# A change to a kernel

A Trainium2 kernel in raw Bass. Each change is traced through the code before it is run; then its result is given, and at the end why.

## The inputs

The reference program's inputs, by name, type and shape:

~~~text
x: float32 [2, 1024, 256]
ctx_1024: float32 [2, 64, 256]
L0_attn_W_in: float32 [256, 64]
L0_attn_b_in: float32 [64]
L0_attn_W_gate: float32 [256, 256]
L0_attn_b_gate: float32 [256]
L0_attn_W_out: float32 [256, 256]
L0_attn_b_out: float32 [256]
L0_attn_A: float32 [64, 64]
L0_attn_Bm: float32 [64, 64]
L0_attn_C: float32 [256, 64]
L0_attn_D: float32 [256, 64]
L0_xattn_Wq: float32 [256, 256]
L0_xattn_bq: float32 [256]
L0_xattn_Wk: float32 [256, 256]
L0_xattn_bk: float32 [256]
L0_xattn_Wv: float32 [256, 256]
L0_xattn_bv: float32 [256]
L0_xattn_Wo: float32 [256, 256]
L0_xattn_bo: float32 [256]
L0_ffn_Wr: float32 [256, 8]
L0_ffn_br: float32 [8]
L0_ffn_W_up: float32 [4, 256, 682]
L0_ffn_b_up: float32 [4, 682]
L0_ffn_W_down: float32 [8, 682, 256]
L0_ffn_b_down: float32 [8, 256]
~~~

## The kernel

This version passes the check below. Parts that the changes do not touch are left out, as marked.

~~~python
from contextlib import ExitStack
import concourse.bass as bass
from concourse import mybir
def decoder_block(
    nc, x, ctx, w_in, b_in, w_gate, b_gate, w_out, b_out, a_mat, b_mat, c_mat, d_mat,
    wq, bq, wk, bk, wv, bv, wo, bo, wr, br, w_up, b_up, w_down, b_down, out,
):
    F32, F32R, BF16 = mybir.dt.float32, mybir.dt.float32r, mybir.dt.bfloat16
    F16 = mybir.dt.float16
    I32, U32 = mybir.dt.int32, mybir.dt.uint32
    ALU, ACT, AX = mybir.AluOpType, mybir.ActivationFunctionType, mybir.AxisListType
    B, T, D = x.shape
    P = 128
    KC = D // P
    TOK = B * T
    L = 8
    CH = T // L
    NT = TOK // P
    NB = 4
    BLK = TOK // NB
    TPB = BLK // P
    NS = w_in.shape[1]
    SE = ctx.shape[1]
    DK = 16
    HD = D // DK
    PR = HD // 2
    E = wr.shape[1]
    TOP = TOK // E
    NG = w_up.shape[0]
# ... lines 30 to 32 left out
    FP = FC * P
    FR = F - (FC - 1) * P
    assert 3 * FR + 2 == P
    RW = D + E
# ... lines 37 to 46 left out
    SOFTMAX_AT = (slice(0, NT - TPB), slice(NT - TPB, NT))
    es = ExitStack()
    with es:
# ... lines 50 to 54 left out
        def place(name, shape, dt, at=None):
# ... lines 56 to 59 left out
            if at is None:
                at = top[0]
# ... lines 62 to 68 left out
        ident = place("ident", [P, P], F32)
# ... lines 70 to 110 left out
        br_all = place("br_all", [P, E], F32)
# ... lines 112 to 120 left out
        lgt = place("lgt", [P, NT, E], F32)
        X = place("X", [P, NT, RW], F32)
# ... lines 123 to 189 left out
        idx = place("idx", [P, NT], I32)
        XG = place("XG", [P, NT, RW], F32)
        FTH = place("FTH", [P, 4, KC, TOP], F32R, offset_of["X"])
        FTL = place("FTL", [P, 4, KC, TOP], F32R, end_of["FTH"])
# ... lines 194 to 200 left out
        WUH = place("WUH", [P, 2, KC, FP], F32R)
        WUL = place("WUL", [P, 2, KC, FP], F32R)
# ... lines 203 to 237 left out
        gt = place("gt", [P, E, NT], BF16)
# ... lines 239 to 251 left out
        bank = [es.enter_context(nc.psum_tensor(f"bank{k}", [P, 512], F32)) for k in range(8)]
# ... lines 253 to 255 left out
        def sem(name):
            return es.enter_context(nc.semaphore(name))
# ... lines 258 to 261 left out
        def batch_of(g, later):
            t = g - LAG["lg"] - later
            return t // TPB if 0 <= t < NT and t % TPB == TPB - 1 else None
# ... lines 265 to 275 left out
        def product(name, k):
            turn_of[name] = (k, uses[k])
            uses[k] += 1
# ... lines 279 to 330 left out
        for g in UNITS:
            n = block_of(g, "x1t")
            if n is not None:
# ... lines 334 to 342 left out
            for half in range(2):
                if live(g, "sc"):
                    t = g - LAG["sc"]
                    product(("sc", t // TPB, 2 * (t % TPB) + half), 4 + half)
# ... lines 347 to 353 stand in the diff
                    product(("nmt", block_of(g, "nmt")), 0)
                if half == 0 and live(g, "pv"):
                    product(("pv", g - LAG["pv"]), 7)
            for c in range(KC):
                if block_of(g - c, "q") is not None:
# ... lines 359 to 372 left out
        product("idx", 7)
        FPAIRS = FC // 2
        expert_steps = [("gt", 0)]
        for e in range(E):
# ... lines 377 to 379 left out
            if 0 < e < E - 1:
                expert_steps.append(("gt", e + 1))
            expert_steps.append(("up", e, 1))
            if e == 0:
                expert_steps.append(("gt", 1))
            expert_steps.append(("up", e, 2))
        expert_steps.append(("dn", E - 1))
        UP_BANKS = (0, 1, 2, 7)
# ... lines 388 to 393 stand in the diff
                for h in range(2):
                    product(step + (h,), 3 + h)
        for q in range(NT // 2):
            product(("sum", q), (5, 6, 0, 1, 2, 7)[q % 6])
        def bank_of(name):
            return bank[turn_of[name][0]]
        def wait_filled(eng, name):
            k, u = turn_of[name]
            eng.wait_ge(filled[k], u + 1)
        def wait_moved(eng, name):
            k, u = turn_of[name]
            eng.wait_ge(moved[k], u + 1)
# ... lines 406 to 409 left out
        def phase2_over(eng):
            wait_moved(eng, ("lgt", NB - 1))
        def sem_filled(name):
            return filled[turn_of[name][0]]
        def sem_moved(name):
            return moved[turn_of[name][0]]
# ... lines 416 to 418 left out
        x_in = [sem(f"x_in{n}") for n in range(NB)]
# ... lines 420 to 422 left out
        kv_in, bias1_in, bias2_in = sem("kv_in"), sem("bias1_in"), sem("bias2_in")
# ... lines 424 to 447 left out
        lm_made, ex_made, s2_made, routed_made = [
            sem(n) for n in ("lm_made", "ex_made", "s2_made", "routed_made")]
        routed_out, summed_out = sem("routed_out"), sem("summed_out")
        cand_made, cnt_act, rest_made = sem("cand_made"), sem("cnt_act"), sem("rest_made")
# ... lines 452 to 457 stand in the diff
        wu_hi, wu_lo_pool, wu_lo_dve = sem("wu_hi"), sem("wu_lo_pool"), sem("wu_lo_dve")
        wd_hi, wd_lo, wd_lo_dve = sem("wd_hi"), sem("wd_lo"), sem("wd_lo_dve")
        fth_made = sem("fth_made")
        mid_made, mh_made = sem("mid_made"), sem("mh_made")
# ... lines 462 to 477 left out
        def _(sp):
# ... lines 479 to 487 left out
            with nc.allow_non_contiguous_dma(reason="short bias columns"):
# ... lines 489 to 496 left out
                sp.dma_start(bv_all[:], bv.rearrange("(a n) -> a n", a=1).to_broadcast([P, D])).then_inc(kv_in, 16)
# ... lines 498 to 500 left out
            with nc.allow_non_contiguous_dma(reason="short bias columns"):
                sp.dma_start(bo_all[:], bo.rearrange("(a n) -> a n", a=1).to_broadcast([P, D]))\
                    .then_inc(bias2_in, 16)
                sp.dma_start(br_all[:], br.rearrange("(a n) -> a n", a=1).to_broadcast([P, E]))\
                    .then_inc(bias2_in, 16)
                sp.dma_start(wr_s[:, :, 0:E], wr.rearrange("(c p) n -> p c n", p=P)).then_inc(bias2_in, 16)
                full = (FC - 1) * P
                for g in range(NG):
                    sp.dma_start(b_up_c[:, g, 0:FC - 1], b_up[g, 0:full].rearrange("(c p) -> p c", p=P))\
                        .then_inc(bias2_in, 16)
                for k in range(3):
                    sp.dma_start(b_up_c[FR * k:FR * k + FR, :, FC - 1], b_up[:, full:F].rearrange("g p -> p g"))\
                        .then_inc(bias2_in, 16)
# ... lines 514 to 598 left out
        def _(pool):
# ... lines 600 to 608 left out
            pool.tensor_copy(mx_s[NS:P, NS:P], ident[NS:P, NS:P]).then_inc(mx_made, 1)
# ... lines 610 to 662 left out
            for c in range(KC):
                wait_moved(pool, ("kt", c))
                for b in range(B):
                    pool.tensor_tensor(
                        KM[:, b, c], kt_s[:, c, b * SE:(b + 1) * SE].unsqueeze(1).to_broadcast([P, HD // KC, SE]),
                        mask_hi3[:].unsqueeze(2).to_broadcast([P, HD // KC, SE]), ALU.mult).then_inc(km_made, 1)
# ... lines 669 to 671 left out
            pool.tensor_tensor(kl_s[:], kf_s[:], kh_s[:].bitcast(F32), ALU.subtract).then_inc(kl_made, 1)
            pool.wait_ge(kl_made, 1)
            def scale(k, width=1, shifted=True):
                at = slice(k, k + width)
                pool.wait_ge(ln_var, k + width)
                link(pool.tensor_scalar(var_eps[:, at].unsqueeze(2), mean_var[:, at, 1:2], EPS, None, ALU.add))
                pool.tensor_tensor(rstd[:, at], var_eps[:, at], neg_half[:, 0:width], ALU.pow).then_inc(ln_pool, 1)
# ... lines 679 to 683 left out
            for g in UNITS:
# ... lines 685 to 687 left out
                if n is not None:
                    if n == 0:
                        pool.wait_ge(bias2_in, 16 * (6 + NG))
# ... lines 691 to 694 left out
                if live(g, "z2"):
# ... lines 696 to 698 left out
                    if t < BY_POOL:
                        pool.tensor_scalar(X[:, t, 0:D], X[:, t, 0:D], mean_var[:, k, 0:1], rstd[:, k:k + 1],
                                           ALU.subtract, ALU.mult).then_inc(ln2_out, 1)
# ... lines 702 to 707 left out
            def down_low(e):
# ... lines 709 to 713 left out
                pool.tensor_tensor(WDL[:, e % 3, 0:FC - 1], WDR[:, e % 2, 0:FC - 1],
                                   WDH[:, e % 3, 0:FC - 1].bitcast(F32), ALU.subtract)
                pool.wait_ge(wd_masked, e + 1)
                pool.tensor_tensor(WDL[:, e % 3, FC - 1], last, WDH[:, e % 3, FC - 1].bitcast(F32), ALU.add)\
# ... lines 718 to 721 left out
            down_low(1)
            wait_moved(pool, "idx")
            pool.wait_ge(routed_out, 16 * B)
            pool.wait_ge(summed_out, 16 * B)
# ... lines 726 to 732 stand in the diff
                    pool.wait_ge(scattered[e - 1], 32)
                for h in range(2):
                    wait_moved(pool, ("dn", e, h))
                    pool.indirect_dma_start(
                        summed, bass.IndirectOffsetOnAxis(ap=idx[:, 2 * e + h:2 * e + h + 1].bitcast(U32), axis=0),
                        OUT[:, (2 * e + h) % 4, :], None, compute_op=ALU.add).then_inc(scattered[e], 16)
                if e + 3 < LOW_BY_DVE:
                    down_low(e + 3)
                if e == 2:
                    pool.iota(row_id[:], pattern=[[1, NT], [NT, P]], base=0, channel_multiplier=0).then_inc(rows_ready, 1)
                    pool.tensor_copy(own_row[:], idx[:, NT - 2:NT]).then_inc(rows_ready, 1)
                    pool.tensor_copy(ident_r[:], ident[:]).then_inc(rows_ready, 1)
            def lower_half(q):
                pool.wait_ge(yh_made, q + 1)
                pool.tensor_tensor(YL[:, q], Y[:, 2 * (BY_PE + q):2 * (BY_PE + q) + 2, :].rearrange("p t d -> p (t d)"),
                                   YH[:, q].bitcast(F32), ALU.subtract).then_inc(yl_made, 1)
# ... lines 749 to 755 left out
        def _(act):
# ... lines 757 to 764 left out
            def whole(w, src, arrived):
                act.wait_ge(arrived, 16)
                act.activation(w[0][:], src[:], ACT.Copy).then_inc(w_hi, 1)
            whole(WIN, win_s, win_in)
            def x_high(n):
                for c in range(KC):
                    wait_filled(act, ("xt", n, c))
                    act.activation(XH[:, n, c], bank_of(("xt", n, c))[:], ACT.Copy).then_inc(xh_made, 1)
            x_high(0)
            for n in range(NB):
# ... lines 775 to 779 left out
                act.activation(HU[NS:P, n * BLK:(n + 1) * BLK], bank_of(("u", n))[NS:P, :], ACT.Identity,
                               bias=b_in_c[NS:P, :]).then_inc(sem_moved(("u", n)), 1)
                m = POWERS[n]
                wait_filled(act, ("tw", m))
                act.activation(TW[:, n + 1, :], bank[5][0:NS, 0:NS], ACT.Copy).then_inc(moved[5], 1)
# ... lines 785 to 787 left out
            def gate_out(g):
                n, c = g // 2, g % 2
                wait_filled(act, ("gate", g))
                act.activation(G[:, n, c], bank_of(("gate", g))[:], ACT.Sigmoid,
                               bias=b_gate_c[:, c:c + 1]).then_inc(sem_moved(("gate", g)), 1)
            for i in range(L):
                if POWER_AT.get(i, 256) < 256:
                    m = POWER_AT[i]
                    wait_filled(act, ("tw", m))
                    act.activation(TW[:, 4 + i, :], bank[5][0:NS, 0:NS], ACT.Copy).then_inc(moved[5], 1)
                if i == 0:
                    act.wait_ge(bias1_in, 16 * 3)
                if i == 1:
                    wait_filled(act, "cd")
                    act.activation(cdt_s[:], bank[0][:, 0:D], ACT.Copy).then_inc(moved[0], 1)
                    wait_filled(act, "ctx")
                    for c in range(KC):
                        got = bank[1][:, c * P:(c + 1) * P].rearrange("p (b s) -> p b s", b=B)
                        last = act.activation(ctd_s[:, c], got.unsqueeze(2).to_broadcast([P, B, 2, SE]), ACT.Copy)
                    last.then_inc(moved[1], 1)
                if i == 4:
                    wait_filled(act, "w1")
                    act.activation(W1[:], bank[3][:, 0:D], ACT.Copy).then_inc(moved[3], 1)
# ... lines 811 to 815 left out
            for k in range(len(LEVELS)):
# ... lines 817 to 824 left out
                if k == 2:
                    wait_moved(act, ("kt", 0))
                    wait_moved(act, ("kt", 1))
                    got = kt_s[:].rearrange("p c (b s) -> p c b s", b=B)
# ... lines 829 to 831 left out
                if k == 3:
                    act.wait_ge(kf_made, 2)
                    act.activation(kh_s[:], kf_s[:], ACT.Copy).then_inc(kh_made, 1)
# ... lines 835 to 856 left out
            for g in UNITS:
# ... lines 858 to 869 left out
                for half in range(2):
# ... lines 871 to 873 left out
                    if half == 0 and block_of(g, "nmt") is not None:
# ... lines 875 to 884 left out
                        act.activation(QS[KQ:P, n % 2, 0, :], bank[0][0:32, :], ACT.Copy).then_inc(qm_made, 1)
                        act.activation(NMT[0:32, n % 2, :], bank[0][0:32, :], ACT.Copy).then_inc(moved[0], 1)
# ... lines 887 to 898 left out
                if live(g, "att"):
# ... lines 900 to 903 left out
                    act.activation(ATH[:, t % 2], bank_of(("att", t))[:, 0:D], ACT.Copy).then_inc(ath_made, 1)
                n = batch_of(g, 0)
                if n is not None:
                    wait_filled(act, ("lg", n))
                    if n:
                        wait_filled(act, ("lgt", n - 1))
                    act.activation(LGT[:], bank_of(("lg", n))[:, 0:P], ACT.Copy).then_inc(sem_moved(("lg", n)), 1)
                if live(g, "x2t"):
# ... lines 912 to 915 left out
                    act.activation(X2T[:, t % TPB, :], bank_of(("x2t", t))[:, 0:D], ACT.Copy)\
                        .then_inc(sem_moved(("x2t", t)), 1)
# ... lines 918 to 922 left out
            act.activation(X[:, :, D:RW], S2[:], ACT.Copy).then_inc(routed_made, 1)
# ... lines 924 to 934 left out
            def up_high(g, part=None):
# ... lines 936 to 941 left out
                if part is None:
                    act.activation(WUH[:, g % 2], WUR[:, g % 2], ACT.Copy).then_inc(wu_hi, 1)
# ... lines 944 to 947 left out
            def tokens_spread(part):
                at = slice(part * NT // 2, (part + 1) * NT // 2)
# ... lines 950 to 968 left out
            def middle_high(e, p):
# ... lines 970 to 981 left out
                if p < FPAIRS - 1:
                    act.activation(MH[:, e % 4, 2 * p:2 * p + 2], mid, ACT.Copy).then_inc(mh_made, 1)
                else:
                    act.activation(MH[:, e % 4, FC - 2], mid[:, 0], ACT.Copy)
                    act.activation(MH[:, e % 4, FC - 1], mid[:, 1], ACT.Identity, bias=stack_one[:, 0:1],
                                   scale=stack_sign[:, 0:1]).then_inc(mh_made, 1)
# ... lines 988 to 998 stand in the diff
                        down_high(e + 1)
                    if step[2] == 1 and e % GS == 0 and 2 <= e // GS + 1 < NG:
                        up_high(e // GS + 1)
            for h in range(2):
                wait_filled(act, ("dn", E - 1, h))
                act.activation(OUTH[:, h], bank[3 + h][:, 0:D], ACT.Copy, scale=XG[:, NT - 2 + h, D + E - 1:D + E])\
                    .then_inc(outh_made, 1)
            for q in range(UNITS_BY_PE):
                act.wait_ge(y_in[BY_PE + q], 16)
                act.activation(YH[:, q], Y[:, 2 * (BY_PE + q):2 * (BY_PE + q) + 2, :].rearrange("p t d -> p (t d)"),
                               ACT.Copy).then_inc(yh_made, 1)
# ... lines 1010 to 1012 left out
        def _(pe):
            order = [0] * 8
            def turn(name):
                k, u = turn_of[name]
                assert order[k] == u, name
                order[k] += 1
                if u:
                    pe.wait_ge(moved[k], u)
                return bank[k]
# ... lines 1022 to 1049 left out
            def x_transposed(n):
                pe.wait_ge(x_in[n], 16)
                for c in range(KC):
# ... lines 1053 to 1055 left out
                    last.then_inc(sem_filled(("xt", n, c)), 1)
# ... lines 1057 to 1060 left out
            for n in range(NB):
                if n + 1 < NB:
                    x_transposed(n + 1)
                if n == 0:
                    pe.wait_ge(ab_in, 48)
                    o = turn("ab")
                    pe.transpose(o[0:NS, 0:P], ab_s[:, :], ident[:]).then_inc(filled[3], 1)
# ... lines 1068 to 1074 left out
                ]).then_inc(sem_filled(("u", n)), 1)
# ... lines 1076 to 1096 left out
            def gate_half(g, half):
# ... lines 1098 to 1103 left out
                if half == 1:
                    last.then_inc(sem_filled(("gate", g)), 1)
            for i in range(L):
                o = turn(("step", i))
                if i:
                    wait_moved(pe, ("step", i - 1))
                pe.matmul(o[0:NS, 0:B * CH], ab_s[:], hu4[:, :, i, :], start=True, stop=True)\
                    .then_inc(sem_filled(("step", i)), 1)
# ... lines 1112 to 1161 left out
            def state_output(n):
# ... lines 1163 to 1165 left out
                for c in range(KC):
                    o = turn(("y", n, c))
                    pe.matmul(o[:, :], W1[:, c * P:(c + 1) * P], HU[:, n * BLK:(n + 1) * BLK], start=True, stop=True)\
                        .then_inc(sem_filled(("y", n, c)), 1)
# ... lines 1170 to 1173 left out
            def mixer_out(t):
# ... lines 1175 to 1181 left out
                last.then_inc(sem_filled(("z1", t)), 1)
# ... lines 1183 to 1189 left out
            def queries(n, c):
# ... lines 1191 to 1195 left out
                last.then_inc(sem_filled(("q", n, c)), 1)
            def high_scores(t, c):
# ... lines 1198 to 1203 left out
                pe.matmul(o[:, :], QH[:, n % 2, c, s * P:(s + 1) * P],
                          KM[:, n // 2, c].rearrange("p h k -> p (h k)"), start=True, stop=True)\
                    .then_inc(sem_filled(("mx", t, c)), 1)
# ... lines 1207 to 1213 left out
            def scores(m, j):
# ... lines 1215 to 1224 left out
                pe.matmul(o[:, :], KS[:, j, m // 2, :], QS[:, r, j, :], start=True, stop=True)\
                    .then_inc(sem_filled(("sc", m, j)), 1)
            def weighted(t, half):
# ... lines 1228 to 1237 left out
                if half == 1:
                    last.then_inc(sem_filled(("pv", t)), 1)
            def attention_transposed(t):
# ... lines 1241 to 1244 left out
                last.then_inc(sem_filled(("att", t)), 1)
            def attention_out(t):
# ... lines 1247 to 1250 left out
                ]).then_inc(sem_filled(("z2", t)), 1)
            def x2_transposed(t):
# ... lines 1253 to 1256 left out
                last.then_inc(sem_filled(("x2t", t)), 1)
            def logits(n, parts):
                if n == 0:
                    pe.wait_ge(bias2_in, 16 * (6 + NG))
# ... lines 1261 to 1267 left out
                if TPB - 1 in parts:
                    last.then_inc(sem_filled(("lg", n)), 1)
            def logits_transposed(n):
                o = turn(("lgt", n))
                wait_moved(pe, ("lg", n))
                pe.transpose(o[:, 0:P], LGT[:], ident[:]).then_inc(sem_filled(("lgt", n)), 1)
            for g in UNITS:
                if live(g, "z1"):
                    mixer_out(g - LAG["z1"])
                if block_of(g, "x1t") is not None:
# ... lines 1278 to 1280 left out
                        state_output(n)
                for q in GATE_UNITS.get(g, ()):
                    gate_half(q, 0)
                    gate_half(q, 1)
                for half in range(2):
# ... lines 1286 to 1292 stand in the diff
                    if half == 0 and block_of(g, "nmt") is not None:
                        maxima_transposed(block_of(g, "nmt"))
                    if live(g, "pv"):
                        weighted(g - LAG["pv"], half)
                for c in range(KC):
                    if block_of(g - c, "q") is not None:
                        queries(block_of(g - c, "q"), c)
                if live(g, "att"):
# ... lines 1301 to 1306 stand in the diff
                if n == NB - 1:
                    logits(n, (TPB - 1,))
                if g - LAG["x2t"] == NT - 1:
                    logits(NB - 1, range(TPB - 1))
                if live(g, "x2t"):
                    x2_transposed(g - LAG["x2t"])
            pe.wait_ge(s2_made, 2)
            o = turn("st")
            pe.transpose(o[:, 0:P], S2[:].rearrange("p t e -> p (t e)"), ident[:]).then_inc(filled[0], 1)
            pe.wait_ge(masks_made, 1)
            for r in range(ROUNDS):
                o = turn(("tot", r))
# ... lines 1319 to 1321 left out
                pe.matmul(o[:, 0:3], same_expert[:], cnt[:, r, :], start=False, stop=True)\
                    .then_inc(sem_filled(("tot", r)), 1)
# ... lines 1324 to 1333 left out
            o = turn("pe")
# ... lines 1335 to 1337 left out
            first_rows = cie[:].rearrange("p (e b) j -> p e b j", b=B)[:, :, 0, NT // B - 1:NT // B]
            pe.matmul(second, ones_b[:], first_rows.to_broadcast([P, E, NT // B]), start=False, stop=False)
            pe.matmul(o[:, 0:P], ones_b[:], rows_g, start=False, stop=True).then_inc(filled[5], 1)
            o = turn("ids")
# ... lines 1342 to 1345 left out
                                 OHT[:, t].rearrange("p s e -> p (s e)"), start=(t == 0), stop=(t == NT - 1))
            last.then_inc(filled[6], 1)
            pe.wait_ge(lh_made, 1)
            o = turn("idx")
# ... lines 1350 to 1359 stand in the diff
            def up(e, p):
                g = e // GS
                if p == 0:
# ... lines 1363 to 1373 stand in the diff
                last.then_inc(sem_filled(("up", e, p)), 1)
            def down(e):
                pe.wait_ge(wd_hi, e + 1)
                wait_down_low(pe, e)
                for h, p in ((0, 0), (1, 0), (0, 1), (0, 2), (1, 1), (1, 2)):
                    o = turn(("dn", e, h)) if p == 0 else bank_of(("dn", e, h))
                    if h == 0:
                        wait_moved(pe, ("up", e, p))
                    cols = slice(h * P, (h + 1) * P)
                    for f in range(2 * p, 2 * p + 2):
                        if f < FC - 1:
                            for k, (a, b) in enumerate(((MH, WDH), (MH, WDL), (ML, WDH))):
                                pe.matmul(o[:, 0:D], a[:, e % 4, f, cols], b[:, e % 3, f],
                                          start=(f == 0 and k == 0), stop=False)
                        else:
                            pe.matmul(o[:, 0:D], ML[:, e % 4, f, cols], WDL[:, e % 3, f], start=False, stop=True)\
                                .then_inc(filled[3 + h], 1)
            wait_moved(pe, "st")
            wait_moved(pe, "idx")
# ... lines 1393 to 1400 left out
            for q in range(NT // 2):
# ... lines 1402 to 1405 left out
                for i in range(2):
                    at = slice(i * D, (i + 1) * D)
# ... lines 1408 to 1415 left out
                last.then_inc(sem_filled(("sum", q)), 1)
        @block.vector
        def _(dve):
            link = chain(dve, dve_step)
            def low(w, src, n):
                dve.wait_ge(w_hi, n)
                dve.tensor_tensor(w[1][:], src[:], w[0][:].bitcast(F32), ALU.subtract).then_inc(w_lo, 1)
            low(WIN, win_s, 1)
            def x_low(n):
                for c in range(KC):
                    dve.wait_ge(xh_made, KC * n + c + 1)
                    dve.tensor_tensor(XL[:, n, c], bank_of(("xt", n, c))[:], XH[:, n, c].bitcast(F32), ALU.subtract)\
                        .then_inc(sem_moved(("xt", n, c)), 1)
# ... lines 1429 to 1455 left out
            def masks(part):
# ... lines 1457 to 1473 left out
                if part == 2:
                    link(dve.tensor_copy(step_f[:], tok_i[:]))
                    for b in range(B):
                        at = slice(b * NT // B, (b + 1) * NT // B)
# ... lines 1478 to 1495 left out
            for i in range(L):
                name = ("step", i)
                wait_filled(dve, name)
                got = bank_of(name)[0:NS, 0:B * CH].rearrange("p (b c) -> p b c", b=B)
                dst = hu4[:, :, i + 1, :] if i + 1 < L else HS[:, :, 1:CH + 1]
                dve.tensor_copy(dst, got).then_inc(sem_moved(name), 1)
# ... lines 1502 to 1505 left out
            for k, d in enumerate(LEVELS):
                name = ("carry", k)
                wait_filled(dve, name)
                if k == 0:
                    wait_moved(dve, ("step", L - 1))
                else:
                    wait_moved(dve, ("carry", k - 1))
                dve.tensor_tensor(HS[:, :, 1 + d:CH + 1], HS[:, :, 1 + d:CH + 1],
                                  bank_of(name)[0:NS, 0:B * (CH - d)].rearrange("p (b c) -> p b c", b=B), ALU.add)\
                    .then_inc(sem_moved(name), 1)
                if k in V_AT:
# ... lines 1517 to 1520 left out
                    got, bias = [w.rearrange("p (j h d) -> p j h d", j=PR, h=2) for w in (bank[4 + b][:, 0:D], bv_all[:])]
# ... lines 1522 to 1527 left out
            for q in range(4):
# ... lines 1529 to 1532 left out
                got = bank_of(name)[0:NS, :].rearrange("p (i b c) -> p b i c", i=2, b=B)[:, :, i0:, :]
                dve.tensor_tensor(to, to, got, ALU.add).then_inc(sem_moved(name), 1)
            def gated(n):
                for c in range(KC):
                    wait_filled(dve, ("y", n, c))
                    wait_moved(dve, ("gate", 2 * n + c))
                    dve.tensor_tensor(G[:, n, c], bank_of(("y", n, c))[:], G[:, n, c], ALU.mult)\
                        .then_inc(sem_moved(("y", n, c)), 1)
            gated(0)
            gated(1)
            def add(which, t, name):
# ... lines 1544 to 1547 left out
                dve.tensor_tensor(r, bank_of(name)[:, 0:D], r, ALU.add).then_inc(sem_moved(name), 1)
# ... lines 1549 to 1556 left out
            def maxima(t, c):
                name = ("mx", t, c)
                wait_filled(dve, name)
                half = HD // KC
                dve.tensor_reduce(NMF[:, t % 2, c * half:(c + 1) * half],
                                  bank_of(name)[:].rearrange("p (h k) -> p h k", k=SE), AX.X, ALU.max,
                                  negate=True).then_inc(sem_moved(name), 1)
# ... lines 1564 to 1569 left out
                if n >= 2 and s == 0:
                    wait_filled(dve, ("nmt", n - 2))
                dve.tensor_copy(NMS[:, n % 2, s, :, 0, :], by_pair(t)).then_inc(nm_hi, 1)
            def maxima_low(t):
                dve.wait_ge(nm_hi, t + 1)
# ... lines 1575 to 1580 stand in the diff
                dve.wait_ge(ln_pool, k + 1)
                dve.tensor_scalar(X[:, t, 0:D], X[:, t, 0:D], mean_var[:, k, 0:1], rstd[:, k:k + 1],
                                  ALU.subtract, ALU.mult).then_inc(ln2_out_dve, 1)
            def largest(part):
                at = SOFTMAX_AT[part]
                wait_moved(dve, ("lgt", (NB - 2, NB - 1)[part]))
                link(dve.tensor_reduce(mxl[:, at], lgt[:, at], AX.X, ALU.max))
                dve.tensor_tensor(lm[:, at], lgt[:, at], mxl[:, at].unsqueeze(2).to_broadcast([P, at.stop - at.start, E]),
                                  ALU.subtract).then_inc(lm_made, 1)
            def probabilities(part):
                at = SOFTMAX_AT[part]
                dve.wait_ge(ex_made, part + 1)
                link(dve.tensor_reduce(sm[:, at], ex[:, at], AX.X, ALU.add))
                link(dve.reciprocal(rcp[:, at], sm[:, at]))
                dve.tensor_tensor(S2[:, at], ex[:, at], rcp[:, at].unsqueeze(2).to_broadcast([P, at.stop - at.start, E]),
# ... lines 1596 to 1598 left out
            def inverse_sums(t):
                wait_filled(dve, ("pv", t))
                dve.reciprocal(REC[:, t % 2, :].unsqueeze(2), weighted_sums(t)[:, :, DK:DK + 1]).then_inc(rec_made, 1)
            def attended(t):
# ... lines 1603 to 1605 left out
                dve.tensor_tensor(ATT[:, t % TPB, :].rearrange("p (h d) -> p h d", d=DK), weighted_sums(t)[:, :, 0:DK],
                                  REC[:, t % 2, :].unsqueeze(2).to_broadcast([P, HD, DK]), ALU.mult)\
                    .then_inc(sem_moved(("pv", t)), 1)
            for g in UNITS:
                z1, mx, pv, z2 = [g - LAG[k] for k in ("z1", "mx", "pv", "z2")]
                if live(g, "z1"):
                    add(1, z1, ("z1", z1))
# ... lines 1613 to 1619 left out
                if live(g, "z1"):
                    statistics(1, z1, ("z1", z1))
                if live(g, "mx"):
                    maxima(mx, 1)
# ... lines 1624 to 1637 stand in the diff
                    inverse_sums(pv)
                if live(g, "mx"):
                    maxima_low(mx)
                if live(g, "pv"):
                    attended(pv)
                for c in range(KC):
                    n = block_of(g - c, "q")
                    if n is not None:
                        dve.wait_ge(q_hi, KC * n + c + 1)
                        dve.scalar_tensor_tensor(QL[:, n % 2, c], bank_of(("q", n, c))[:], bq_c[:, c:c + 1],
                                                 QH[:, n % 2, c].bitcast(F32), ALU.add, ALU.subtract)\
                            .then_inc(sem_moved(("q", n, c)), 1)
                if live(g - 1, "z2") and BY_POOL <= z2 - 1 < LATE - 1:
                    second_normalise(z2 - 1)
                if live(g, "att"):
                    t = g - LAG["att"]
                    dve.wait_ge(ath_made, t + 1)
                    dve.tensor_tensor(ATL[:, t % 2].rearrange("p c k -> p (c k)"), bank_of(("att", t))[:, 0:D],
                                      ATH[:, t % 2].rearrange("p c k -> p (c k)").bitcast(F32), ALU.subtract)\
                        .then_inc(sem_moved(("att", t)), 1)
                if live(g, "z2"):
                    add(2, z2, ("z2", z2))
# ... lines 1660 to 1665 stand in the diff
                    masks(part)
                if z2 == NT - 1:
                    largest(0)
                if z2 == NT:
# ... lines 1670 to 1675 left out
            dve.tensor_copy(ident_e, ident[:, 0:E])
# ... lines 1677 to 1682 left out
            for r in range(ROUNDS):
# ... lines 1684 to 1701 left out
                dve.tensor_scalar(junk_n[:], bank_of(name)[:, 0:3], TOP - 0.5, 0.0, ALU.is_ge, ALU.add,
                                  accum_out=over[:, r:r + 1]).then_inc(sem_moved(name), 1)
# ... lines 1704 to 1728 left out
            dve.tensor_tensor(flat(cxe), flat(cie), flat(eq), ALU.subtract).then_inc(prefix_in, 1)
            dve.tensor_scalar(sl[2][:], ge[:], -4096.0, 4096.0, ALU.mult, ALU.add)
            wait_filled(dve, "pg")
            dve.tensor_tensor(flat(sl[0]), bank[4][:, 0:P], flat(gt), ALU.mult).then_inc(moved[4], 1)
# ... lines 1733 to 1742 left out
            def one_hot(out, k, b):
                at = slice(b * h, (b + 1) * h)
# ... lines 1745 to 1756 left out
            dve.tensor_tensor(ym[:], bank[6][:, 0:P].rearrange("p (s e) -> p s e", e=E),
                              mask_own[:].unsqueeze(1).to_broadcast([P, 16, E]), ALU.mult).then_inc(moved[6], 1)
            wait_moved(dve, "ids")
            link(dve.tensor_reduce(lk[:], ym[:], AX.X, ALU.add))
            dve.tensor_tensor(lh[:], lk[:].unsqueeze(1).to_broadcast([P, 8, 16]),
                              mask_lo3[:].unsqueeze(2).to_broadcast([P, 8, 16]), ALU.mult).then_inc(lh_made, 1)
            wait_filled(dve, "idx")
            dve.tensor_copy(idx[:], bank[7][:, 0:16]).then_inc(moved[7], 1)
# ... lines 1765 to 1773 left out
            def middle_low(e, p):
# ... lines 1775 to 1777 left out
                if p < FPAIRS - 1:
                    fs = slice(2 * p, 2 * p + 2)
                    dve.tensor_tensor(ML[:, e % 4, fs], mid, MH[:, e % 4, fs].bitcast(F32), ALU.subtract)\
                        .then_inc(sem_moved(("up", e, p)), 1)
                else:
                    dve.tensor_tensor(ML[:, e % 4, FC - 2], mid[:, 0], MH[:, e % 4, FC - 2].bitcast(F32), ALU.subtract)
                    dve.scalar_tensor_tensor(ML[:, e % 4, FC - 1], mid[:, 1], stack_low[:, 0:1],
                                             MH[:, e % 4, FC - 1].bitcast(F32), ALU.mult, ALU.add)\
                        .then_inc(sem_moved(("up", e, p)), 1)
            def down_low(e):
                dve.wait_ge(wd_hi, e + 1)
                dve.tensor_tensor(WDL[:, e % 3, 0:FC - 1], WDR[:, e % 2, 0:FC - 1],
                                  WDH[:, e % 3, 0:FC - 1].bitcast(F32), ALU.subtract)
                dve.scalar_tensor_tensor(WDL[:, e % 3, FC - 1], WDR[:, e % 2, FC - 1], stack_low[:, 1:2],
                                         WDH[:, e % 3, FC - 1].bitcast(F32), ALU.mult, ALU.add)\
                    .then_inc(wd_lo_dve, 1)
# ... lines 1794 to 1802 stand in the diff
                        down_low(e + 1)
                    if step[2] == 2 and e % GS == 0 and e // GS + 1 < NG:
                        g = e // GS + 1
                        dve.wait_ge(wu_hi, g + 1)
                        dve.tensor_tensor(WUL[:, g % 2], WUR[:, g % 2], WUH[:, g % 2].bitcast(F32),
                                          ALU.subtract).then_inc(wu_lo_dve, 1)
                    if step[2] == 2 and e in (E - 3, E - 2):
                        h = e - (E - 3)
                        dve.wait_ge(rows_ready, 2)
                        wait_up_low(dve, NG - 1)
                        dve.tensor_scalar(ROWS[h][:], row_id[:], own_row[:, h:h + 1], None, ALU.is_equal)\
                            .then_inc(rows_made, 1)
                if step[0] == "dn" and e < E - 1:
                    experts_out(e)
            for h in range(2):
                dve.wait_ge(outh_made, h + 1)
                dve.scalar_tensor_tensor(OUTL[:, h], bank[3 + h][:, 0:D], XG[:, NT - 2 + h, D + E - 1:D + E],
                                         OUTH[:, h].bitcast(F32), ALU.mult, ALU.subtract).then_inc(moved[3 + h], 1)
            def last_sum(q):
                if q < BY_PE:
# ... lines 1823 to 1825 left out
                    dve.tensor_tensor(r, bank_of(("sum", q))[:], r, ALU.add).then_inc(sem_moved(("sum", q)), 1)
# ... lines 1827 to 1840 left out
            def last_shift(group):
                t0, count = LAST_GROUPS[group]
                at = slice(2 * NT + t0, 2 * NT + t0 + count)
                dve.wait_ge(ln_pool, 2 * NT + group + 1)
                dve.scalar_tensor_tensor(shift[:, at].unsqueeze(2), mean_var[:, at, 0:1], -1.0,
                                         rstd[:, at].unsqueeze(2), ALU.mult, ALU.mult).then_inc(ln3_shift, 1)
            def last_normalise(group):
                t0, count = LAST_GROUPS[group]
                dve.wait_ge(ln_pool, 2 * NT + group + 1)
                for t in range(t0, t0 + count):
                    k = 2 * NT + t
                    dve.tensor_scalar(Y[:, t, :], added(t), mean_var[:, k, 0:1], rstd[:, k:k + 1],
                                      ALU.subtract, ALU.mult).then_inc(ln3_out_dve, 1)
# ... lines 1854 to 1881 left out
~~~

## The check

Each version is built for the chip and then run in the instruction-level simulator with its race detector on. The run must end, and the outputs must be finite and agree with the reference within bounds. A version can fail by a data race, a semaphore race, a deadlock, NaN or inf, wrong values, a read of memory that it has not written, or a refusal by the build. The simulator fills memory that was never written with NaN and refuses most reads of bytes that still belong to an earlier tile. The race detector takes semaphore waits and drains, with what follows from them, as order. Queue order serves between TensorE's matmuls and transposes, except in the row-tile case below; on another engine it does not order a compute instruction's write after an earlier compute instruction's read, whatever the distance. It also counts as data races, when nothing orders them, two engines on one PSUM bank and 32-partition quadrant, reads included; two matmuls from different row tiles of one tiling mode into one bank and quadrant; and two Pool instructions in which different Q7 cores both read or both write the same 16 partitions, the cores being counted from each operand's start partition. A wait on an engine's compute instruction covers its earlier compute instructions. Most reads of SBUF or PSUM bytes last written under another tensor's name are refused, padding included.

## Change 1, to the kernel above

~~~diff
--- before.py
+++ after.py
@@ -347,7 +347,7 @@
                 if half == 1 and batch_of(g, 0) is not None:
                     product(("lg", batch_of(g, 0)), 2 if batch_of(g, 0) == NB - 1 else 1)
                 if half == 1 and batch_of(g, 1) is not None:
-                    product(("lgt", batch_of(g, 1)), 1)
+                    product(("lgt", batch_of(g, 1)), 4 if batch_of(g, 1) >= NB - 2 else 1)
                 if live(g, "mx"):
                     product(("mx", g - LAG["mx"], half), 2 + half)
                 if half == 0 and block_of(g, "nmt") is not None:
@@ -388,6 +388,8 @@
         for step in expert_steps:
             if step[0] == "up":
                 product(step, UP_BANKS[(step[1] * FPAIRS + step[2]) % len(UP_BANKS)])
+            if step == ("gt", 0):
+                product("first_rows", 3)
             if step[0] == "gt":
                 product(step, 5 + step[1] % 2)
             if step[0] == "dn":
@@ -452,6 +454,7 @@
         cnt_made, rt_made, prefix_in, slots_made, onehot_made, lh_made = [
             sem(n) for n in ("cnt_made", "rt_made", "prefix_in", "slots_made", "onehot_made", "lh_made")]
         gathered = [sem(f"gathered{e}") for e in range(E)]
+        first_rows_in = sem("first_rows_in")
         scattered = [sem(f"scattered{e}") for e in range(E)]
         wu_in, wd_in = [sem("wu_in0"), sem("wu_in1")], [sem("wd_in0"), sem("wd_in1")]
         wd_masked, wu_zero, stack_masks = sem("wd_masked"), sem("wu_zero"), sem("stack_masks")
@@ -726,7 +729,7 @@
             for s in range(NT):
                 pool.indirect_dma_start(
                     XG[:, s, :], None, routed,
-                    bass.IndirectOffsetOnAxis(ap=idx[:, s:s + 1].bitcast(U32), axis=0)).then_inc(gathered[s // 2], 16)
+                    bass.IndirectOffsetOnAxis(ap=idx[:, s:s + 1].bitcast(U32), axis=0)).then_inc(gathered[s // 2] if s else first_rows_in, 16)
             down_low(2)
             for e in range(E - 1):
                 if e:
@@ -988,11 +991,16 @@
             for step in expert_steps:
                 e = step[1]
                 if step[0] == "gt":
+                    if e == 0:
+                        wait_filled(act, "first_rows")
+                        act.activation(FTH[:, 0, :, 0:P], bank_of("first_rows")[:, 0:TOP].rearrange("p (c n) -> p c n", c=KC),
+                                       ACT.Copy).then_inc(fth_made, 1)
                     wait_filled(act, step)
                     if e >= 4:
                         wait_filled(act, ("up", e - 4, FPAIRS - 1))
-                    act.activation(FTH[:, e % 4], bank_of(step)[:, :].rearrange("p (c n) -> p c n", c=KC), ACT.Copy)\
-                        .then_inc(fth_made, 1)
+                    got = bank_of(step)[:, :].rearrange("p (c n) -> p c n", c=KC)
+                    at = slice(P if e == 0 else 0, TOP)
+                    act.activation(FTH[:, e % 4, :, at], got[:, :, at], ACT.Copy).then_inc(fth_made, 1)
                 if step[0] == "up":
                     middle_high(*step[1:])
                     if step[2] == 0 and 3 <= e + 1 < E:
@@ -1286,7 +1294,7 @@
                     if live(g, "sc"):
                         t = g - LAG["sc"]
                         scores(t // TPB, 2 * (t % TPB) + half)
-                    if half == 1 and batch_of(g, 1) is not None:
+                    if half == 1 and batch_of(g, 1) is not None and batch_of(g, 1) < NB - 2:
                         logits_transposed(batch_of(g, 1))
                     if live(g, "mx"):
                         high_scores(g - LAG["mx"], half)
@@ -1301,6 +1309,8 @@
                     attention_transposed(g - LAG["att"])
                 if live(g, "z2"):
                     attention_out(g - LAG["z2"])
+                if batch_of(g, 1) is not None and batch_of(g, 1) >= NB - 2:
+                    logits_transposed(batch_of(g, 1))
                 n = batch_of(g, 0)
                 if n is not None and n < NB - 1:
                     logits(n, range(TPB))
@@ -1350,10 +1360,16 @@
             pe.matmul(o[:, 0:16], lh[:].rearrange("p a l -> p (a l)"), mask_16[:], start=True, stop=True)\
                 .then_inc(filled[7], 1)
             def tokens(e):
+                if e == 0:
+                    o = turn("first_rows")
+                    pe.wait_ge(first_rows_in, 16)
+                    for c in range(KC):
+                        last = pe.transpose(o[:, c * P:(c + 1) * P], XG[:, 0, c * P:(c + 1) * P], ident[:])
+                    last.then_inc(sem_filled("first_rows"), 1)
                 o = turn(("gt", e))
-                pe.wait_ge(gathered[e], 32)
+                pe.wait_ge(gathered[e], 16 if e == 0 else 32)
                 for c in range(KC):
-                    for h in range(2):
+                    for h in range(1 if e == 0 else 0, 2):
                         last = pe.transpose(o[:, (2 * c + h) * P:(2 * c + h + 1) * P],
                                             XG[:, 2 * e + h, c * P:(c + 1) * P], ident[:])
                 last.then_inc(sem_filled(("gt", e)), 1)
@@ -1363,11 +1379,23 @@
                     if e % GS == 0:
                         pe.wait_ge(wu_hi, g + 1)
                         wait_up_low(pe, g)
-                    wait_moved(pe, ("gt", e))
+                    if e == 0:
+                        pe.wait_ge(fth_made, 2)
+                    else:
+                        wait_moved(pe, ("gt", e))
                 o = turn(("up", e, p))
                 for i in range(2):
                     f = 2 * p + i
                     cols = slice(f * P, (f + 1) * P)
+                    if (e, p, i) == (0, 0, 0):
+                        for n, (w, x) in enumerate(((WUH, FTH), (WUL, FTH), (WUH, FTL))):
+                            if x is FTL:
+                                wait_moved(pe, "first_rows")
+                                wait_moved(pe, ("gt", e))
+                            for c in range(KC):
+                                pe.matmul(o[:, 0:TOP], w[:, 0, c, cols], x[:, 0, c], start=(n == 0 and c == 0),
+                                          stop=(n == 2 and c == KC - 1))
+                        continue
                     last = split_matmuls(o[:, i * TOP:(i + 1) * TOP], [
                         ((WUH[:, g % 2, c, cols], WUL[:, g % 2, c, cols]), (FTH[:, e % 4, c], FTL[:, e % 4, c]))
                         for c in range(KC)])
@@ -1575,6 +1603,14 @@
                 ns = NMS[:, t // TPB % 2, t % TPB]
                 dve.tensor_tensor(ns[:, :, 1, :], by_pair(t), ns[:, :, 0, :].bitcast(F32), ALU.subtract)\
                     .then_inc(nm_made, 1)
+            def biased(n):
+                if n == 0:
+                    dve.wait_ge(bias2_in, 16 * (6 + NG))
+                wait_filled(dve, ("lgt", n))
+                got = bank_of(("lgt", n))[:, 0:P].rearrange("p (s e) -> p s e", s=TPB)[:, :, 0:E]
+                dve.tensor_tensor(lgt[:, TPB * n:TPB * n + TPB, :], got,
+                                  br_all[:].unsqueeze(1).to_broadcast([P, TPB, E]), ALU.add)\
+                    .then_inc(sem_moved(("lgt", n)), 1)
             LATE = NT - 3
             def second_normalise(t):
                 k = norm_at[2, t]
@@ -1624,14 +1660,8 @@
                 if live(g, "z1"):
                     mean_variance(1, z1)
                 n = batch_of(g, 1)
-                if n is not None:
-                    if n == 0:
-                        dve.wait_ge(bias2_in, 16 * (6 + NG))
-                    wait_filled(dve, ("lgt", n))
-                    got = bank_of(("lgt", n))[:, 0:P].rearrange("p (s e) -> p s e", s=TPB)[:, :, 0:E]
-                    dve.tensor_tensor(lgt[:, TPB * n:TPB * n + TPB, :], got,
-                                      br_all[:].unsqueeze(1).to_broadcast([P, TPB, E]), ALU.add)\
-                        .then_inc(sem_moved(("lgt", n)), 1)
+                if n is not None and n < NB - 2:
+                    biased(n)
                 if live(g, "mx"):
                     maxima_high(mx)
                 if live(g, "pv"):
@@ -1660,6 +1690,9 @@
                     statistics(2, z2, ("z2", z2))
                     if z2 >= LATE:
                         mean_variance(2, z2)
+                n = batch_of(g, 1)
+                if n is not None and n >= NB - 2:
+                    biased(n)
                 if live(g - 1, "z2") and z2 - 1 >= LATE - 1:
                     second_normalise(z2 - 1)
                 for part in TABLES_AT.get(g, ()):
@@ -1794,9 +1827,15 @@
             for step in expert_steps:
                 e = step[1]
                 if step[0] == "gt":
-                    dve.wait_ge(fth_made, e + 1)
-                    dve.tensor_tensor(FTL[:, e % 4], bank_of(step)[:, :].rearrange("p (c n) -> p c n", c=KC),
-                                      FTH[:, e % 4].bitcast(F32), ALU.subtract).then_inc(sem_moved(step), 1)
+                    got = bank_of(step)[:, :].rearrange("p (c n) -> p c n", c=KC)
+                    if e == 0:
+                        dve.wait_ge(fth_made, 1)
+                        dve.tensor_tensor(FTL[:, 0, :, 0:P], bank_of("first_rows")[:, 0:TOP].rearrange("p (c n) -> p c n", c=KC),
+                                          FTH[:, 0, :, 0:P].bitcast(F32), ALU.subtract).then_inc(sem_moved("first_rows"), 1)
+                    dve.wait_ge(fth_made, e + 2)
+                    at = slice(P if e == 0 else 0, TOP)
+                    dve.tensor_tensor(FTL[:, e % 4, :, at], got[:, :, at], FTH[:, e % 4, :, at].bitcast(F32),
+                                      ALU.subtract).then_inc(sem_moved(step), 1)
                 if step[0] == "up":
                     middle_low(*step[1:])
                     if step[2] == 1 and LOW_BY_DVE <= e + 1 < E:
~~~

### Trace

1. The hunks in order.
- Product list: `("lgt", n)` for n ≥ NB−2, that is n = 2 and 3, goes to bank 4 instead of bank 1. Its place in the list stays at `half == 1`, after `product(("sc", ...), 4 + half)`.
- Expert list: new product `"first_rows"` on bank 3, registered before `("gt", 0)`.
- New semaphore `first_rows_in`.
- Pool: gather s = 0 increments `first_rows_in`; `gathered[0]` now gets only gather s = 1.
- ACT: an extra copy from bank 3 into `FTH[:, 0, :, 0:P]`; the `("gt", 0)` copy shrinks to columns P:TOP; `fth_made` gains one increment.
- PE unit loop: `logits_transposed` stays in the half loop for n < 2 and moves after `attention_out` for n ≥ 2.
- PE `tokens`: e = 0 is split over bank 3 (h = 0) and bank 5 (h = 1), with new waits.
- PE `up`: for e = 0 the wait becomes `fth_made >= 2`; a hand-written matmul group for (0, 0, 0).
- DVE: new `biased(n)`, called at the old place for n < 2 and after the z2 block for n ≥ 2.
- DVE expert loop: a split `FTL` write for e = 0; the `fth_made` wait becomes e + 2.

2. Shapes. `idx` is `[P, NT]` and is copied from `bank[7][:, 0:16]`, so NT = 16 and TPB = 4. The `gt` bank of 512 columns is viewed as KC × TOP and written at `(2 * c + h) * P`, so KC = 2 and TOP = 256. `gathered[s // 2]` over 16 gathers gives E = 8, and TOK / E = 2048 / 8 = 256 agrees.

3. Does PE take bank 4 in the registered order? `turn` asserts `order[k] == u`. Where they are live, in unit g the list registers `sc` half 0 on bank 4, `sc` half 1 on bank 5, then `lgt` for n ≥ 2 on bank 4. Where they are live, PE issues `scores` half 0, `scores` half 1, later `logits_transposed`, and any `scores` of the next unit after that. The products registered in between on printed lines use banks 2, 3, 0 and 7. The bank numbers of `q`, `att`, `z2` and `x2t` are in lines 359 to 372, left out. On bank 1 the removal of two uses only renumbers later turns through `uses[k]`. The printed order holds.

4. Is `moved[4]` counted in order with two engines incrementing it? `turn(("lgt", n))` waits `moved[4] >= u`, so the transpose starts after every earlier use of bank 4 is moved. DVE increments after `wait_filled(dve, ("lgt", n))`. The next use waits `moved[4] >= u + 1`, which only that DVE increment can supply, because the next consumer cannot run before its fill. The chain is strict, so no wait can be met by a different increment, and no two engines meet on the bank.

5. Can the later `biased(n)` close a cycle? PE's `logits_transposed(n)` needs ACT's `LGT` copy for `("lg", n)`, issued in unit g − 1, and the previous bank 4 reader. DVE's `biased(n)` now follows `add(2, z2, ...)`, which needs `attention_out`; PE issues `attention_out` before the transpose, so both queues have the same order. After it PE issues `logits` and `x2_transposed(g - LAG["x2t"])`. If that tile needed `second_normalise(z2 - 1)` of the same unit, DVE reaches it after `biased`, whose transpose precedes on PE. DVE never waits on a PE instruction that lies behind one waiting on a later DVE instruction. ACT's wait `wait_filled(act, ("lgt", n - 1))` comes four units later. The `LAG` values and the readers of `sc` are left out.

6. Readers of `lgt`. `largest(0)` runs at `z2 == NT - 1` and waits `wait_moved(dve, ("lgt", 2))`. In the unit body `biased` stands before `largest`, so even in the same unit DVE has issued the increment it waits for. It reads tiles 0 to 11. Batches 0 and 1 were formerly covered through bank 1's count; now they are covered because a wait on DVE's `biased(2)` covers DVE's earlier instructions. `phase2_over` waits on `("lgt", 3)`, now no earlier a DVE instruction, which covers at least as much of DVE. PE's earlier work is covered through the fill, also no earlier than before. One loss is possible: a later first use of bank 1 no longer follows `lgt` 3, but it follows its own predecessor on bank 1 by `turn`. `LGT` overwrite by ACT is still guarded by the fill of `("lgt", n - 1)`.

7. The gather semaphores. s = 0 gives `first_rows_in` = 16, s = 1 gives `gathered[0]` = 16, s = 2 and 3 give `gathered[1]` = 32, s = 14 and 15 give `gathered[7]` = 32. PE waits 16, 16, then 32 for e ≥ 1. The Trainium skill, "DMA: Bandwidth & Descriptors", states that only the full count means all data landed; each wait here is the full count. No other printed line waits on `gathered[0]`; a leftover wait for 32 in omitted lines cannot be checked. Readers of `XG[:, 0]` for scaling in `experts_out(0)` are left out; they follow the `dn` fill, which follows the PE waits.

8. Bank 3 numbering. The hard-coded uses are `filled[3 + h]` in `down`, and `moved[3 + h]` in the last `OUTL`; these are increments by one, and the waits go through `turn_of`. `first_rows` adds one fill, by `last.then_inc(sem_filled("first_rows"), 1)`, and one move, by DVE. `("dn", 0, 0)` then waits for that move. PE calls `turn("first_rows")` in `tokens(0)`, the first expert step, after every earlier bank 3 use. The count is consistent.

9. Layout of `first_rows`. PE writes columns 0:128 (c = 0) and 128:256 (c = 1). ACT reads `[:, 0:TOP]` as c = 2, n = 128, matching `FTH[:, 0, :, 0:P]`. For `("gt", 0)` PE writes h = 1 only: columns 128:256 and 384:512 of bank 5. `got[:, :, 128:256]` reads c × 256 + 128..255, exactly those columns. The unwritten halves are never read, and token order in `FTH` is unchanged.

10. `fth_made`. Values: 1 after `first_rows`, 2 after `gt` 0, 3 after `gt` 1, 9 after `gt` 7. DVE waits 1, then e + 2: 2, 3, 9. ACT and DVE on bank 3: DVE reads after `fth_made >= 1`. On bank 5: after `fth_made >= 2`. ACT on bank 5 and DVE on bank 3 may overlap, on different banks. Only ACT increments, in queue order. All waits match.

11. `FTH` aliases `X` and `FTL` follows it. The new ACT write waits for the bank 3 fill, which follows PE's `wait_moved(pe, "idx")` and gather 0. Pool issues gather 0 after `routed_out` and `summed_out` reach 16 × B, so the DMA reads of `X` are complete. The old write had the same chain through `gathered[0]`; the new one keeps it through `first_rows_in`. DVE's `FTL` write inherits it through `fth_made`.

12. The (0, 0, 0) group. After `fth_made >= 2` both halves of `FTH[:, 0]` are written. Terms: WUH·FTH, WUL·FTH, then the two `wait_moved` lines, then WUH·FTL. `start` is set on the first of six matmuls only, and no other matmul enters that bank during the pause. g = 0, so `w[:, 0]` is the right slot; `wu_hi` and `wait_up_low` precede. With `continue`, i = 1 sets `last`, its group writes columns 256:512, and its `start` clears bits only after the first group is finished. Its `FTL` reads, and those of p = 1 and 2, lie behind the same PE waits. DVE's two moves depend only on ACT and earlier PE work, so the waits end. The body of `split_matmuls` is left out; the three terms match those of `down`.

13. Weighing. No printed line yields a fault. The riskiest new access is PE's read of `FTL[:, 0]` in the (0, 0, 0) group, closed by `wait_moved(pe, "first_rows")` and `wait_moved(pe, ("gt", e))`. Next is bank 4's reuse, closed by `pe.wait_ge(moved[k], u)`. Residual doubt lies in omitted bank assignments and lags, where a turn assertion or a cycle could arise. The forecast is that the version passes.

Verdict before the run: it passes the check (chance of passing: 77 in 100).

### Result

The version passed the check. It also gave the right result on a Trainium2 chip.

## Why change 1 passed

A near version failed with a data race:

~~~text
PsumBankConflict: PSUM bank conflict (core 0): Activation READ(bank5) and the earlier PE WRITE(bank5) both use PSUM bank 5, partitions 0-31, and nothing orders them: the earlier instruction is PE instruction #729 and engine Activation is only synchronized with PE instructions through #727.
Prior Instruction I-2898 :  PE Matmult out=[dt.float32@bank5_set+384:[[512, 128], [1, 128]]] in=[dt.float32@ident_49_set:[[128, 128], [1, 128]], dt.float32@XG_166_set+392:[[4224, 128], [1, 128]]] start_tensor_calc=True stop_tensor_calc=True is_transpose=True tile_size=(128, 128) tile_position=(0, 0)  update:S[filled5]++1
[cut]
~~~

From that version to this one (the hunks that bear on the fault; 2 others are left out):

~~~diff
--- before.py
+++ after.py
@@ -389,4 +389,6 @@
             if step[0] == "up":
                 product(step, UP_BANKS[(step[1] * FPAIRS + step[2]) % len(UP_BANKS)])
+            if step == ("gt", 0):
+                product("first_rows", 3)
             if step[0] == "gt":
                 product(step, 5 + step[1] % 2)
@@ -991,6 +993,6 @@
                 if step[0] == "gt":
                     if e == 0:
-                        act.wait_ge(first_turned, 1)
-                        act.activation(FTH[:, 0, :, 0:P], bank_of(step)[:, :].rearrange("p (c n) -> p c n", c=KC)[:, :, 0:P],
+                        wait_filled(act, "first_rows")
+                        act.activation(FTH[:, 0, :, 0:P], bank_of("first_rows")[:, 0:TOP].rearrange("p (c n) -> p c n", c=KC),
                                        ACT.Copy).then_inc(fth_made, 1)
                     wait_filled(act, step)
@@ -1359,14 +1361,14 @@
                 .then_inc(filled[7], 1)
             def tokens(e):
+                if e == 0:
+                    o = turn("first_rows")
+                    pe.wait_ge(first_rows_in, 16)
+                    for c in range(KC):
+                        last = pe.transpose(o[:, c * P:(c + 1) * P], XG[:, 0, c * P:(c + 1) * P], ident[:])
+                    last.then_inc(sem_filled("first_rows"), 1)
                 o = turn(("gt", e))
-                if e == 0:
-                    pe.wait_ge(first_rows_in, 16)
-                else:
-                    pe.wait_ge(gathered[e], 32)
-                for h in range(2):
-                    if e == 0 and h == 1:
-                        last.then_inc(first_turned, 1)
-                        pe.wait_ge(gathered[e], 16)
-                    for c in range(KC):
+                pe.wait_ge(gathered[e], 16 if e == 0 else 32)
+                for c in range(KC):
+                    for h in range(1 if e == 0 else 0, 2):
                         last = pe.transpose(o[:, (2 * c + h) * P:(2 * c + h + 1) * P],
                                             XG[:, 2 * e + h, c * P:(c + 1) * P], ident[:])
@@ -1828,5 +1831,6 @@
                     if e == 0:
                         dve.wait_ge(fth_made, 1)
-                        dve.tensor_tensor(FTL[:, 0, :, 0:P], got[:, :, 0:P], FTH[:, 0, :, 0:P].bitcast(F32), ALU.subtract)
+                        dve.tensor_tensor(FTL[:, 0, :, 0:P], bank_of("first_rows")[:, 0:TOP].rearrange("p (c n) -> p c n", c=KC),
+                                          FTH[:, 0, :, 0:P].bitcast(F32), ALU.subtract).then_inc(sem_moved("first_rows"), 1)
                     dve.wait_ge(fth_made, e + 2)
                     at = slice(P if e == 0 else 0, TOP)
~~~

The easiest place to break is the early start on expert 0, where ACT copies the first gathered tile while PE may still be transposing the second. In the near version both halves lay in bank 5. ACT waited only on `first_turned`, then read columns 0:128 and 256:384, while PE went on to write columns 128:256 and 384:512. The message names `bank5_set+384`, the last transpose (c = 1, h = 1, instruction #729, carrying `filled5`), and says ACT is synchronized only through #727, the last h = 0 transpose.

The deciding rule is from the Trainium skill, "PSUM — Partial Sum Buffer": two engines on one bank and quadrant collide even at disjoint columns. The message agrees with it.

The passing version closes this with `product("first_rows", 3)`. The h = 0 transposes go to bank 3, and ACT reads them after `wait_filled(act, "first_rows")`. Bank 5 is read only after `wait_filled(act, step)`, which follows both of its transposes. DVE reads bank 3 after `fth_made >= 1` and bank 5 after `fth_made >= 2`. Its new increment of `sem_moved("first_rows")` guards the reuse of bank 3 by `("dn", 0, 0)` and, through `wait_moved(pe, "first_rows")`, PE's read of `FTL`.

The trace in hindsight. The forecast was right, decided by steps 9 and 10, which put the two halves in banks 3 and 5 and ordered ACT and DVE on each by `fth_made`. Two details are off, and neither bears on the forecast. In step 5, ACT's `wait_filled(act, ("lgt", n - 1))` comes four units after the `LGT` copy of batch n − 1 but only three after its transpose, since `batch_of(g, 1)` lies one unit later and TPB is 4. Step 8's list of hard-coded bank 3 uses leaves out the earlier `filled[3]` of `"ab"` and `moved[3]` of `"w1"`, which are also increments by one. Step 10 did not state that PE's bank 5 writes overlap ACT's bank 3 read, the overlap that the separate bank makes safe, so step 13 ranked the `FTL` read above it. Steps 3, 5, 7 and 12 rested on left-out lines; step 11 assumed `routed_out` counts the DMA reads of `X`. The pass settles the doubts on the turn assertion, a cycle from the lags, and a leftover wait for 32 on `gathered[0]`.

To carry over. When a change lets ScalarE or VectorE start on part of a PSUM result while TensorE still writes the rest, check that the early part has its own bank or quadrant; disjoint columns of one bank still collide.
